# A change to a kernel

A Trainium2 kernel in raw Bass. Each change is traced through the code before it is run; then its result is given, and at the end why.

## The inputs

From the reference program:

~~~python
kernel_name = 'mk_decoder_postln_d4_seqx_r8_2b7f1e'
~~~

The reference program's inputs, by name, type and shape:

~~~text
x: float32 [8, 56, 256]
ctx_512: float32 [8, 1500, 64]
L0_attn_Wq: float32 [256, 2048]
L0_attn_Wk: float32 [256, 1024]
L0_attn_Wv: float32 [256, 1024]
L0_attn_Wg: float32 [256, 8]
L0_attn_Wc: float32 [2048, 256]
L0_attn_bc: float32 [256]
L0_xattn_Wq: float32 [2048, 256]
L0_xattn_w_kc_q: float32 [16, 128, 192]
L0_xattn_w_kc_kv: float32 [16, 128, 64]
L0_xattn_W_qr: float32 [16, 192, 64]
L0_xattn_W_kr: float32 [16, 64, 64]
L0_xattn_Wo: float32 [256, 2048]
L0_ffn_w_router: float32 [256, 128]
L0_ffn_w_gate: float32 [256, 1024]
L0_ffn_w_up: float32 [256, 1024]
L0_ffn_w_down: float32 [128, 256]
L0_ffn_amplitudes: float32 [128, 8, 2]
L0_ffn_expert_scale: float32 [128]
L0_ffn_shared_w_gate: float32 [256, 256]
L0_ffn_shared_w_up: float32 [256, 256]
L0_ffn_shared_w_down: float32 [256, 256]
L1_attn_q_weight: float32 [256, 256]
L1_attn_k_weight: float32 [256, 256]
L1_attn_v_weight: float32 [256, 256]
L1_attn_o_weight: float32 [256, 256]
L1_attn_q_bias: float32 [256]
L1_attn_k_bias: float32 [256]
L1_attn_v_bias: float32 [256]
L1_attn_o_bias: float32 [256]
L1_xattn_Wq: float32 [256, 256]
L1_xattn_Wkv_expand: float32 [512, 64]
L1_xattn_Wout: float32 [256, 256]
L1_ffn_router_w: float32 [16, 256]
L1_ffn_router_bias: float32 [16]
L1_ffn_Wu: float32 [16, 256, 128]
L1_ffn_Wg: float32 [16, 256, 128]
L1_ffn_Wd: float32 [16, 128, 256]
L1_ffn_Su: float32 [1, 256, 256]
L1_ffn_Sg: float32 [1, 256, 256]
L1_ffn_Sd: float32 [1, 256, 256]
L2_attn_q_w: float32 [256, 256]
L2_attn_kv_w: float32 [128, 256]
L2_attn_c_w: float32 [256, 256]
L2_xattn_Wq: float32 [2048, 256]
L2_xattn_w_kc_q: float32 [16, 128, 192]
L2_xattn_w_kc_kv: float32 [16, 128, 64]
L2_xattn_W_qr: float32 [16, 192, 64]
L2_xattn_W_kr: float32 [16, 64, 64]
L2_xattn_Wo: float32 [256, 2048]
L2_ffn_gate_w: float32 [8, 256]
L2_ffn_w_gate: float32 [8, 128, 256]
L2_ffn_w_up: float32 [8, 128, 256]
L2_ffn_w_down: float32 [8, 256, 128]
L2_ffn_sh_gate: float32 [256, 256]
L2_ffn_sh_up: float32 [256, 256]
L2_ffn_sh_down: float32 [256, 256]
L2_ffn_se_gate_w: float32 [1, 256]
L3_attn_norm_w: float32 [256]
L3_attn_wq: float32 [2048, 256]
L3_attn_wk: float32 [2048, 256]
L3_attn_wv: float32 [2048, 256]
L3_attn_wo: float32 [256, 2048]
L3_attn_qA: float32 [16, 256]
L3_attn_qB: float32 [2048, 16]
L3_attn_kA: float32 [16, 256]
L3_attn_kB: float32 [2048, 16]
L3_attn_vA: float32 [16, 256]
L3_attn_vB: float32 [2048, 16]
L3_attn_oA: float32 [16, 2048]
L3_attn_oB: float32 [256, 16]
L3_xattn_Wq: float32 [2048, 256]
L3_xattn_w_kc_q: float32 [16, 128, 192]
L3_xattn_w_kc_kv: float32 [16, 128, 64]
L3_xattn_W_qr: float32 [16, 192, 64]
L3_xattn_W_kr: float32 [16, 64, 64]
L3_xattn_Wo: float32 [256, 2048]
L3_ffn_router_w: float32 [8, 256]
L3_ffn_wg: float32 [8, 256, 176]
L3_ffn_wu: float32 [8, 256, 176]
L3_ffn_wd: float32 [8, 176, 256]
L3_ffn_sg: float32 [256, 352]
L3_ffn_su: float32 [256, 352]
L3_ffn_sd: float32 [352, 256]
~~~

## The kernel

This version passes the check below. Parts that the changes do not touch are left out, as marked.

~~~python
import concourse.bass as bass
from concourse import mybir
from contextlib import ExitStack
F32 = mybir.dt.float32
ALU = mybir.AluOpType
ACT = mybir.ActivationFunctionType
AX = mybir.AxisListType
B, T, D = 8, 56, 256
TP = 64
NT = B * T
J = B // 2
KT = D // 128
L, LC, LT = 1500, 64, 12
LP = L // LT
# ... lines 15 to 17 left out
        self.handle = handle
        self.base = 0
        self.n = 0
    def next(self):
        self.n += 1
        return self.handle, 1
    def at(self, k):
        return self.base + k
    def last(self):
        return self.base + self.n
class Core:
    def __init__(self, nc, ctx, dram):
# ... lines 30 to 34 left out
        self.ctx_pos = sb("ctx_pos", [LP, J, LT, 2, LC])
        self.ctx_feat = sb("ctx_feat", [128, J, L])
        self.ident = sb("ident", [128, 128])
# ... lines 38 to 45 left out
        self.ps = ctx.enter_context(nc.psum_tensor("ps", [128, 8, 512], F32))
        self.loaded = {}
        self.shared, self.taken = [], 0
    def at(self, off, n, parts=128):
        assert off + n <= ARENA, (off, n)
        return self.arena[0:parts, off:off + n]
    def sem(self, name):
        return Sem(self.ctx.enter_context(self.nc.semaphore(name)))
    def stage_sem(self):
        if self.taken == len(self.shared):
            self.shared.append(self.sem("stage_%d" % self.taken))
        self.taken += 1
        sem = self.shared[self.taken - 1]
        sem.base, sem.n = sem.base + sem.n, 0
        return sem
    def load(self, eng, group, items):
        if group not in self.loaded:
            self.loaded[group] = self.sem("load_" + group)
# ... lines 64 to 66 left out
class Stage:
# ... lines 68 to 77 left out
    def sem(self, what):
        return self.c.stage_sem()
# ... lines 80 to 100 left out
def norm_scalar(c, s, act, last):
# ... lines 102 to 105 left out
    if not last:
        act.wait_ge(s.x_turned.handle, s.x_turned.at(1))
        c.nc.scalar.copy(c.x_feat[:, 0, :, :], c.ps[:, 2, :].rearrange("p (b t) -> p b t", b=B)).then_inc(*s.act_chain.next())
        act.wait_ge(s.act_chain.handle, s.act_chain.last())
def norm_tensor(c, s, pe, last):
    if last:
        return
    for j in range(J):
        pe.wait_ge(s.x_normed.handle, s.x_normed.at(j + 1))
        for k in range(KT):
            t = c.nc.tensor.transpose(c.ps[:, 2 + k, j * 128:(j + 1) * 128],
                                      c.x_tok[:, j, k * 128:(k + 1) * 128], c.ident[:])
    t.then_inc(*s.x_turned.next())
def norm_store(c, s, sp, out):
    rows = out.rearrange("(j h) t d -> h t j d", h=2)
    sp.wait_ge(s.x_normed.handle, s.x_normed.at(J))
    stored = s.sem("stored")
    for h in range(2):
        sp.dma_start(rows[h], c.x_tok[h * TP:h * TP + T, :, :]).then_inc(stored.handle, 16)
# ... lines 125 to 131 left out
def L0_LOADS(c):
    flat = lambda a: a.rearrange("p a b n -> p (a b n)")
    return [("L0_start", [("x_feat", flat(c.x_feat[:])), ("L0a_Wk", c.at(4096, 2048)), ("L0a_Wg", c.at(12288, 16)),
                          ("L0a_after", c.at(12304, 128)), ("L0a_tri", c.at(12688, T))]),
            ("L0_queries", [("L0a_Wq", c.at(0, 4096))]),
            ("context", [("ctx", c.ctx_pos[:].rearrange("p j l h d -> p (j l h d)")),
                         ("ctx_cos", c.at(32256, LT * LC, LP)), ("ctx_sin", c.at(32256 + LT * LC, LT * LC, LP))]),
            ("L0_values", [("L0a_Wv", c.at(6144, 2048))]),
            ("L0_rest", [("ident", c.ident[:]), ("L0a_half", c.at(12432, 256)), ("L0a_causal", c.at(12744, T)),
                         ("L0a_bc", c.at(12800, D)), ("x_tok", c.x_tok[:].rearrange("p j d -> p (j d)")),
                         ("L0a_Wc", c.at(8192, 4096)), ("heads8", c.heads8[:]), ("heads16", c.heads16[:])])]
def l0_attention(c, prefetch):
# ... lines 144 to 169 left out
    cos, sin = c.at(32256, LT * LC, LP), c.at(32256 + LT * LC, LT * LC, LP)
    flipped = c.at(32256 + 2 * LT * LC, LT * 2 * LC, LP).rearrange("p (l h d) -> p l h d", l=LT, h=2)
    rotated = s.sem("rotated")
    projected = s.sem("projected")
    out_act = s.sem("copied_act")
    out_dve = s.sem("copied_dve")
    padded = s.sem("padded")
    gates_in, lg_exp, lg_in, lg_ln, masked_in = (s.sem(x) for x in ("gates", "lg_exp", "lg_in", "lg_ln", "masked"))
    diffs, gate_exp, gate_in = s.sem("diffs"), s.sem("gate_exp"), s.sem("gate_in")
    scored, squared, a_in, summed, rs_in, diag_in, spread_mm, rn_in, weighed, y_in, projected_y = (
        s.sem(x) for x in ("scored", "squared", "a_in", "summed", "rs_in", "diag_in", "spread_mm", "rn_in",
                           "weighed", "y_in", "projected_y"))
    banks = [("k", g) for g in range(GH)] + [("q", h) for h in range(2 * GH)] + [("v", i) for i in range(2 * J)]
    banks += [("context", i) for i in range(J * LT // 4)]
# ... lines 184 to 186 left out
    def copied(eng, n):
        if n >= 0:
            done = out_act if n % 2 else out_dve
            eng.wait_ge(done.handle, done.at(n // 2 + 1))
    def copy_out(n):
        kind, i = banks[n]
        bank = c.ps[:, 2 + n % 6, :]
# ... lines 194 to 197 left out
        if kind == "context":
            j, g = i // (LT // 4), i % (LT // 4)
            return c.ctx_feat[:, j, g * 4 * LP:(g + 1) * 4 * LP], bank[:, 0:4 * LP]
        return v[:, i // 2, (i % 2) * 512:(i % 2 + 1) * 512], bank
    with nc.Block(no_gpsimd_drain=True) as block:
# ... lines 203 to 209 left out
        def _(pool):
# ... lines 211 to 218 left out
            for g in range(GH):
# ... lines 220 to 222 left out
                for h in range(2):
                    nc.gpsimd.tensor_tensor(diag[g % 2][:, h], c.ident[0:2 * T, 0:2 * T].unsqueeze(1).broadcast_to([2 * T, J, 2 * T]),
                                            rsum[:, :, h].unsqueeze(2).broadcast_to([2 * T, J, 2 * T]), ALU.mult).then_inc(*diag_in.next())
        @block.tensor
        def _(pe):
# ... lines 228 to 233 left out
            for n, (kind, i) in enumerate(banks):
# ... lines 235 to 238 left out
                if kind == "context":
                    pe.wait_ge(rotated.handle, rotated.at(i // (LT // 4) + 1))
                    for l in range(4):
                        m = nc.tensor.transpose(c.ps[:, 2 + n % 6, l * LP:(l + 1) * LP],
                                                c.ctx_pos[:, i // (LT // 4), i % (LT // 4) * 4 + l, :, :], c.ident[0:LP, 0:LP])
# ... lines 244 to 276 left out
            def sums(g):
                pe.wait_ge(a_in.handle, a_in.at(g + 1))
# ... lines 279 to 322 left out
        def _(act):
# ... lines 324 to 329 left out
            for n in range(1, NB, 2):
                act.wait_ge(projected.handle, projected.at(n + 1))
                nc.scalar.copy(*copy_out(n)).then_inc(*out_act.next())
# ... lines 333 to 338 left out
            def squares(g):
                act.wait_ge(scored.handle, scored.at(g + 1))
                if g >= 2:
                    act.wait_ge(a_in.handle, a_in.at(g - 1))
                nc.scalar.activation(square[g % 2], c.ps[:, 6 + g % 2, 0:NT], ACT.Square, scale=HD ** -0.5).then_inc(*squared.next())
            squares(0)
            for g in range(GH):
# ... lines 346 to 348 left out
                for h in range(2):
                    if g > 0:
                        act.wait_ge(y_in.handle, y_in.at(2 * g - 1 + h))
                    nc.scalar.copy(rnorm[:, h], c.ps[:, 4 + h, 0:NT]).then_inc(*rn_in.next())
            norm_scalar(c, s, act, False)
        @block.vector
        def _(dve):
# ... lines 356 to 374 left out
            for n in range(0, NB, 2):
                dve.wait_ge(projected.handle, projected.at(n + 1))
                nc.vector.tensor_copy(*copy_out(n)).then_inc(*out_dve.next())
                if n in ROTATE_AT:
# ... lines 379 to 383 left out
                    co = cos.rearrange("p (l o d) -> p l o d", l=LT, o=1).broadcast_to([LP, LT, 2, LC])
                    sn = sin.rearrange("p (l o d) -> p l o d", l=LT, o=1).broadcast_to([LP, LT, 2, LC])
                    for lo, hi in ((0, LC // 2), (LC // 2, 0)):
                        nc.vector.tensor_tensor(flipped[:, :, :, lo:lo + LC // 2], x[:, :, :, hi:hi + LC // 2],
                                                sn[:, :, :, lo:lo + LC // 2], ALU.mult).then_inc(*s.dve_chain.next())
# ... lines 389 to 400 left out
            def weights(g):
# ... lines 402 to 404 left out
                nc.vector.tensor_tensor(a[g % 2].rearrange("p (j r t) -> p j r t", j=J, r=2),
                                             square[g % 2].rearrange("p (j r t) -> p j r t", j=J, r=2),
                                             g4[:, g].broadcast_to([128, J, 2, T]), ALU.mult).then_inc(*a_in.next())
# ... lines 408 to 445 left out
X_AT = {"Wqr": 0, "Wkr": 3072, "Wq": 4096, "kcq": 8192, "kckv": 11264, "Wo": 12288, "QZ": 16384, "CT": 19968,
        "C": 23616, "Z": 25664, "buf": 27712, "rope": 36000, "PT": 0, "P": 6144, "RB": 12288}
X3_AT = {"Wq": 4096, "kcq": 8192, "Wqr": 24100, "Wkr": 36424, "kckv": 0, "Wo": 12288, "QZ": 16384, "CT": 19968,
         "C": 27648, "Z": 1024, "buf": 29696, "PT": 0, "P": 6144, "RB": 12288}
HALF = NH * T // 2
SPLIT = UNITS // 2
def cross_attention(c, name, o, rope, now, prefetch):
# ... lines 453 to 456 left out
        tab = c.at(o["rope"], 4 * T, DH).rearrange("p (i t) -> p i t", i=4)
    else:
        wqT = c.at(o["Wq"], 4096).rearrange("p (h n) -> p h n", h=NH)
        kcqT = c.at(o["kcq"], 4096, DH).rearrange("p (e h m) -> p e h m", e=2, h=NH)
    wqr = c.at(o["Wqr"], 3072, 64).rearrange("p (h q) -> p h q", h=NH)
    wkr = c.at(o["Wkr"], 1024, 64).rearrange("p (h d) -> p h d", h=NH)
    kckv = c.at(o["kckv"], 1024).rearrange("p (h d) -> p h d", h=NH)
    wo = c.at(o["Wo"], 4096).rearrange("p (h n) -> p h n", h=NH)
    q2 = c.at(o["QZ"], J * NH * T).rearrange("p (j h t) -> p j h t", j=J, h=NH)
    cm = c.at(o["C"], 2048).rearrange("p (h n) -> p h n", h=8)
    z = c.at(o["Z"], 2048, DH).rearrange("p (h e d) -> p h e d", h=NH, e=2)
    buf = o["buf"]
    qhk = [c.at(buf + i * NT, NT) for i in range(2)]
    prod = [[c.at(buf + (2 + 4 * n + i) * NT, NT, DH) for i in range(4)] for n in range(2)]
    rot = [[c.at(buf + (10 + 2 * n + i) * NT, NT, DH) for i in range(2)] for n in range(4)]
# ... lines 472 to 478 stand in the diff
    peak = c.sb_small[:, 24:32].rearrange("p (i k) -> p i k", k=2)
    sc = [c.ps[:, 3 * e:3 * e + 3, 0:4 * LP] for e in range(2)]
    wide_mm, wide_in = s.sem("wide_mm"), s.sem("wide_in")
    kz_mm, kz_in, fold_mm, fold_in = s.sem("kz_mm"), s.sem("kz_in"), s.sem("fold_mm"), s.sem("fold_in")
    hk_mm, hk_in, big_mm, prod_in, rot_in, lat_mm, lat_in = (
# ... lines 484 to 499 stand in the diff
        return [(0, 0, 0, 128), (1, 1, 0, 128)] if u < SPLIT else [(1, 0, 0, 128), (0, 1, 0, 128)]
    def placed(i):
        return 2 * (i + 1) + 2 * ((i + UNITS - SPLIT) // UNITS)
    with nc.Block(no_gpsimd_drain=True) as block:
        @block.sync
        def _(sp):
            for group, items in now:
                c.load(sp, group, items)
            sp.wait_ge(wide_in.handle, wide_in.at(8))
            sp.wait_ge(lat_in.handle, lat_in.at(4 * NH // 2))
            prefetch(sp)
        @block.gpsimd
        def _(pool):
            nc.gpsimd.memset(ctxT[:, :, HALF:HALF + TP - T], 0.0).then_inc(*padded.next())
# ... lines 514 to 522 left out
            for i in range(NU - 1):
                j, u = i // UNITS, i % UNITS
                pool.wait_ge(kept.handle, kept.at(i + 1))
                for r, e, lo, hi in parts(u):
                    rows, at = slice(r * 64, (r + 1) * 64), 128 * u - HALF * (r ^ e)
                    nc.gpsimd.tensor_copy(ctxT[rows, 2 * j + e, at + lo:at + hi], held[i % 2][rows, lo:hi]).then_inc(*ct_in.next())
            pool.wait_ge(ct_in.handle, ct_in.last())
        @block.tensor
        def _(pe):
# ... lines 532 to 589 left out
                for k in range(KT):
                    for h in range(4 * g, 4 * g + 4):
                        at = k * 256 + (h % 4) * 64
                        m = nc.tensor.matmul(c.ps[:, 4 + g % 2, at:at + 64], wqT[:, h, k * 128:(k + 1) * 128],
                                             kz[g % 2][:, h % 4, :], start=True, stop=True)
                m.then_inc(*fold_mm.next())
            def folded(p):
                pe.wait_ge(fold_in.handle, fold_in.at(p // 2 + 1))
                if p >= 2:
                    pe.wait_ge(lat_in.handle, lat_in.at(4 * (p - 1)))
                for k in range(KT):
                    m = nc.tensor.matmul(c.ps[:, 6 + p % 2, 0:NT], fold[p // 2 % 2][:, k, 2 * (p % 2):2 * (p % 2) + 2, :],
                                         c.x_feat[:, k, :, 0:T], start=(k == 0), stop=(k == KT - 1))
                m.then_inc(*lat_mm.next())
            def score(i, k):
# ... lines 605 to 613 stand in the diff
                    m = nc.tensor.matmul(sc[e][:, k, :], q[e * 64:(e + 1) * 64],
                                         c.ctx_feat[e * 64:(e + 1) * 64, j, k * 4 * LP:(k + 1) * 4 * LP],
                                         start=True, stop=True)
                    if k == 1 and e == 0:
                        m.then_inc(*scored_two.next())
                    if k == 2:
                        m.then_inc(*scored[e].next())
            if rope:
                wide(0)
                for h in range(NH + 2):
                    if h < NH:
                        first(h)
                    if h % 2 == 1 and h < 15:
                        if h == 3:
                            arrived("_last")
# ... lines 629 to 642 left out
                for t in range(8):
                    if t == 4:
                        arrived("_last")
                    wide(t)
                    if 1 <= t <= 4:
                        fold_kz(t - 1)
                    if t == 2:
                        arrived("_next")
                    if 2 <= t <= 5:
                        fold_wq(t - 2)
                    if 3 <= t <= 6:
                        folded(2 * (t - 3))
                        folded(2 * (t - 3) + 1)
            pe.wait_ge(wide_in.handle, wide_in.at(8))
            pe.wait_ge(lat_in.handle, lat_in.at(4 * NH // 2))
# ... lines 658 to 688 stand in the diff
                for e in range(2):
                    pe.wait_ge(exped[e].handle, exped[e].at(NU))
                pe.wait_ge(ct_in.handle, ct_in.at(placed(min(UNITS * (j + 1), NU - 1) - 1)))
                if j == J - 1:
                    pe.wait_ge(ct_last.handle, ct_last.at(2))
                pe.wait_ge(padded.handle, padded.at(1))
                for h in range(8):
                    for e in range(2):
                        m = nc.tensor.matmul(c.ps[e * 64:(e + 1) * 64, j // 2, (j % 2) * D:(j % 2 + 1) * D],
                                             ctxT[:, 2 * j + e, h * T:h * T + TP], cm[:, h, :],
                                             start=h == 0 and j % 2 == 0, stop=h == 7, skip_group_check=True)
                if j % 2 == 1:
                    m.then_inc(*s.y_done.next())
# ... lines 702 to 724 stand in the diff
            norm_tensor(c, s, pe, False)
        @block.scalar
        def _(act):
            nc.scalar.activation(c.warm[:], c.eps[:], ACT.Exp).then_inc(*s.act_chain.next())
            def place(p):
                act.wait_ge(lat_mm.handle, lat_mm.at(p + 1))
                for r in range(2):
                    for e in range(2):
                        nc.scalar.copy(q2[e * 64:(e + 1) * 64, :, (2 * p + r + 8 * e) % NH, :],
                                       valid(c.ps[r * 64:(r + 1) * 64, 6 + p % 2, 0:NT])[:, e::2, :]).then_inc(*lat_in.next())
            if rope:
                for h in range(NH + 2):
                    if h < NH:
                        act.wait_ge(hk_mm.handle, hk_mm.at(h + 1))
                        if h >= 2:
                            act.wait_ge(big_mm.handle, big_mm.at(2 * (h - 1)))
                        nc.scalar.copy(qhk[h % 2], c.ps[:, 2 + h % 2, 0:NT]).then_inc(*hk_in.next())
                    if h % 2 == 1 and h >= 3:
                        place(h // 2 - 1)
            else:
                for t in range(6):
                    if t < 4:
                        act.wait_ge(kz_mm.handle, kz_mm.at(t + 1))
                        if t >= 2:
                            act.wait_ge(fold_mm.handle, fold_mm.at(t - 1))
                        nc.scalar.copy(kz[t % 2].rearrange("p h d -> p (h d)"), c.ps[:, 2 + t % 2, 0:256]).then_inc(*kz_in.next())
                    if t >= 2:
                        place(2 * (t - 2))
                        place(2 * (t - 2) + 1)
            def exp(i, e):
                act.wait_ge(lowered[e].handle, lowered[e].at(i + 1))
                if i == 0:
                    act.wait_ge(wide_in.handle, wide_in.at(8))
# ... lines 758 to 780 stand in the diff
            def wide_out(n):
                dve.wait_ge(wide_mm.handle, wide_mm.at(n + 1))
                kind, g = steps[n]
                if kind == "Z":
                    nc.vector.tensor_copy(z[:, 4 * g:4 * g + 4, :, :].rearrange("p h e d -> p (h e d)"),
                                          c.ps[0:DH, n % 2, :]).then_inc(*wide_in.next())
                else:
                    nc.vector.tensor_copy(cm[:, 2 * g:2 * g + 2, :].rearrange("p h n -> p (h n)"),
                                          c.ps[:, n % 2, :]).then_inc(*wide_in.next())
            if rope:
                wide_out(0)
                for h in range(NH):
                    if h % 2 == 0 and h < 14:
                        wide_out(h // 2 + 1)
                    if h >= 2:
# ... lines 796 to 810 left out
                        nc.vector.tensor_copy(fold[g % 2].rearrange("p k h d -> p (k h d)"), c.ps[:, 4 + g % 2, :]).then_inc(*fold_in.next())
            def rowmax(i):
                dve.wait_ge(scored_two.handle, scored_two.at(i + 1))
                nc.vector.tensor_reduce(peak[:, i % 4, 0:1], sc[0][:, 0:2, :], AX.XY, ALU.max).then_inc(*maxed.next())
                dve.wait_ge(scored[0].handle, scored[0].at(i + 1))
                nc.vector.tensor_reduce(peak[:, i % 4, 1:2], sc[0][:, 2, :], AX.X, ALU.max).then_inc(*maxed.next())
                dve.wait_ge(maxed.handle, maxed.at(2 * (i + 1)))
                nc.vector.tensor_reduce(low[:, i % 4, 0:1], peak[:, i % 4, :], AX.X, ALU.max,
                                        negate=True).then_inc(*lowered[0].next())
                dve.wait_ge(scored[1].handle, scored[1].at(i + 1))
                nc.vector.tensor_reduce(low[:, i % 4, 1:2], sc[1], AX.XY, ALU.max, negate=True).then_inc(*lowered[1].next())
            def invert(i, e):
                dve.wait_ge(exped[e].handle, exped[e].at(i + 1))
                nc.vector.reciprocal(inv[:, i % 4, e:e + 1], total[:, i % 4, e:e + 1]).then_inc(*recip[e].next())
            def divide(i, e):
# ... lines 826 to 835 stand in the diff
                    dve.wait_ge(ct_in.handle, ct_in.at(placed(i - 2)))
                nc.vector.tensor_copy(held[i % 2], c.ps[:, 6, 0:128]).then_inc(*kept.next())
            def keep_last(i):
                j, u = i // UNITS, i % UNITS
                dve.wait_ge(pv_mm.handle, pv_mm.at(i + 1))
                for r, e, lo, hi in parts(u):
                    rows, at = slice(r * 64, (r + 1) * 64), 128 * u - HALF * (r ^ e)
                    nc.vector.tensor_copy(ctxT[rows, 2 * j + e, at + lo:at + hi],
                                          c.ps[rows, 6, lo:hi]).then_inc(*ct_last.next())
            def normalise(i, e):
                invert(i, e)
                divide(i, e)
            for i in range(NU + 1):
                if i < NU:
                    rowmax(i)
                    normalise(i, 0)
# ... lines 852 to 858 stand in the diff
            dve.wait_ge(ct_last.handle, ct_last.last())
            norm_vector(c, s, dve, False)
class Experts:
    def __init__(self, cols, experts, top, chunks, gate_tiles, gate, up, down, downs, router, spread, extra):
        self.cols, self.experts, self.top, self.chunks = cols, experts, top, chunks
        self.hidden, self.gate, self.up, self.down, self.downs = gate_tiles, gate, up, down, downs
        self.router, self.spread, self.extra = router, spread, extra
def feed_forward(c, name, f, now, prefetch, store=None, meanwhile=None):
    nc, s = c.nc, Stage(c, name)
    kind, E, last = name[:2], f.experts, store is not None
    wg = c.at(f.gate, KT * f.hidden).rearrange("p (k n) -> p k n", k=KT)
    wu = c.at(f.up, KT * f.hidden).rearrange("p (k n) -> p k n", k=KT)
    wd = c.at(f.down, f.downs * D).rearrange("p (h n) -> p h n", n=D)
    wr = c.at(f.router, KT * f.cols).rearrange("p (k n) -> p k n", k=KT)
    W = 16384
# ... lines 874 to 884 left out
    logits, expin, exped, comb_in, comb_t, combT_in = (
        s.sem(x) for x in ("logits", "expin", "exped", "comb_in", "comb_t", "combT_in"))
    gu_mm, bc_mm, silu_in, hid_in, down_mm, padded = (
        s.sem(x) for x in ("gu_mm", "bc_mm", "silu_in", "hid_in", "down_mm", "padded"))
# ... lines 889 to 893 left out
    with nc.Block(no_gpsimd_drain=True) as block:
# ... lines 895 to 910 left out
        def _(pe):
# ... lines 912 to 951 left out
            for j in range(J):
                t = nc.tensor.transpose(c.ps[:, 7, j * 128:(j + 1) * 128], comb[:, j, :], c.ident[:])
# ... lines 954 to 966 left out
        def _(act):
            act.wait_ge(expin.handle, expin.at(1))
            nc.scalar.activation(ex, ex, ACT.Exp).then_inc(*exped.next())
            act.wait_ge(exped.handle, exped.last())
            if f.cols > E:
                act.wait_ge(expin.handle, expin.at(2))
                nc.scalar.activation(small[:, 24:28].rearrange("p (j o) -> p j o", j=J),
                                          c.ps[:, 7, 0:J * f.cols].rearrange("p (j e) -> p j e", j=J)[:, :, E:E + 1],
                                          ACT.Exp, scale=-1.0).then_inc(*exped.next())
                act.wait_ge(exped.handle, exped.last())
# ... lines 977 to 985 left out
        def _(dve):
# ... lines 987 to 1037 left out
            dve.wait_ge(exped.handle, exped.at(1))
# ... lines 1039 to 1068 left out
            if f.cols > E:
                dve.wait_ge(exped.handle, exped.at(2))
# ... lines 1071 to 1083 left out
class SmallHeads:
    def __init__(self, c, s, base, hd, scale, mask, v_at=None):
# ... lines 1086 to 1097 left out
        self.pT = c.at(o + 4096, 2048).rearrange("p (i e g q) -> p i e g q", i=4, e=2, g=2)
# ... lines 1099 to 1103 left out
        (self.scored, self.shifted, self.exped, self.turned, self.t_act, self.ctx_mm, self.summed, self.ctx_in,
         self.ctx_t, self.ctxT_in, self.padded, self.q_in, self.k_in, self.v_in) = (s.sem(i) for i in range(14))
# ... lines 1106 to 1113 left out
    def tensor(self, pe, q_steps, k_steps, v_steps):
# ... lines 1115 to 1120 left out
        def scores(g):
            if g > 0:
                pe.wait_ge(self.shifted.handle, self.shifted.at(2 * g))
            k, m_ = divmod(2 * g, self.nm)
# ... lines 1125 to 1132 left out
        def turn(g):
            for i in range(4):
                pe.wait_ge(self.exped.handle, self.exped.at(2 * g + i // 2 + 1))
                if 4 * g + i >= 2:
                    pe.wait_ge(self.t_act.handle, self.t_act.at(4 * g + i - 1))
                for e in range(2):
                    for h in range(2):
                        t = nc.tensor.transpose(c.ps[:, 6 + i % 2, (2 * e + h) * 128:(2 * e + h + 1) * 128],
                                                self.p[:, i, e * 4 + 2 * h:e * 4 + 2 * h + 2, :], c.ident[:])
                t.then_inc(*self.turned.next())
        def context(g):
            if g == 0:
                pe.wait_ge(self.v_in.handle, self.v_in.at(v_steps))
            for i in range(4):
                pe.wait_ge(self.t_act.handle, self.t_act.at(4 * g + i + 1))
                for e in range(2):
                    k, m_ = divmod(2 * g + e, self.nm)
                    f = k * 128 + 32 * i + m_ * self.hd
                    for a in range(2):
                        for h in range(2):
                            m = nc.tensor.matmul(
                                c.ps[h * TP:(h + 1) * TP, a, :].rearrange("p (r n) -> p r n", r=2)[:, :, f:f + self.hd],
                                self.pT[:, i, e, a, h * TP:(h + 1) * TP],
# ... lines 1156 to 1160 left out
        for g in range(self.nm):
            turn(g)
# ... lines 1163 to 1166 left out
        for k in range(KT):
            for j in range(J):
                t = nc.tensor.transpose(c.ps[:, 6 + k, j * 128:(j + 1) * 128], self.ctx[:, j, k * 128:(k + 1) * 128],
                                        c.ident[:])
            t.then_inc(*self.ctx_t.next())
    def vector(self, dve):
        c, s, V = self.c, self.s, self.c.nc.vector
        dve.wait_ge(self.padded.handle, self.padded.at(self.pads))
        for g in range(self.nm):
# ... lines 1176 to 1191 left out
            for a in range(2):
                dve.wait_ge(self.exped.handle, self.exped.at(2 * g + a + 1))
# ... lines 1194 to 1207 left out
    def scalar(self, act):
        c, s, A = self.c, self.s, self.c.nc.scalar
        for g in range(self.nm):
            for a in range(2):
                act.wait_ge(self.shifted.handle, self.shifted.at(2 * g + a + 1))
                p = self.p[:, 2 * a:2 * a + 2, :, 0:T].rearrange("p i e t -> p (i e) t")
                A.activation(p, p, ACT.Exp, scale=self.scale).then_inc(*self.exped.next())
            for i in range(4):
# ... lines 1216 to 1218 left out
                A.copy(self.pT[:, i].rearrange("p e g q -> p (e g q)"), c.ps[:, 6 + i % 2, :]).then_inc(*self.t_act.next())
        for k in range(KT):
            act.wait_ge(self.ctx_t.handle, self.ctx_t.at(k + 1))
            A.copy(self.ctxT[:, k, :, :], c.ps[:, 6 + k, :].rearrange("p (b t) -> p b t", b=B)).then_inc(*self.ctxT_in.next())
# ... lines 1223 to 1234 left out
def quantise(c, s, dve, tm_in, tmax_in, src, res, cb, small, cb_in, done):
# ... lines 1236 to 1285 left out
    V.tensor_tensor(r3, r3, spread(sc), ALU.mult).then_inc(*done.next())
    dve.wait_ge(done.handle, done.last())
# ... lines 1288 to 1309 left out
def l1_attention(c, now, prefetch):
# ... lines 1311 to 1314 left out
    W = 15700
# ... lines 1316 to 1325 left out
    at = SmallHeads(c, s, W, 8, 8 ** -0.5, None)
    resP = at.p.rearrange("p i e t -> p (i e t)")[:, 0:1024].rearrange("p (k b t) -> p k b t", k=KT, b=B)
    cbP = at.p.rearrange("p i e t -> p (i e t)")[:, 1024:2048].rearrange("p (k b t) -> p k b t", k=KT, b=B)
    tm_in, tmax_in, cb_in, cbx_in, cbp_in, quant, wt_mm, wt_in, proj, got, vt_in, v_mm, resp_in = (
        s.sem(x) for x in ("tm_in", "tmax_in", "cb_in", "cbx_in", "cbp_in", "quant", "wt_mm", "wt_in", "proj", "got", "vt_in", "v_mm",
# ... lines 1331 to 1333 left out
    def spread_bias(act):
        nc.scalar.copy(cbx.rearrange("p (n l) -> p n l", l=CL),
                       cb.unsqueeze(2).broadcast_to([128, KT * CH, CL])).then_inc(*cbx_in.next())
    with nc.Block(no_gpsimd_drain=True) as block:
# ... lines 1338 to 1355 left out
        def _(pe):
            pe.wait_ge(c.loaded["L1_attn"].handle, 16 * c.expect["L1_attn"])
            for w_ in range(4):
                for k in range(KT):
                    for o in range(2):
                        t = nc.tensor.transpose(c.ps[:, 2 + w_, k * D + o * 128:k * D + (o + 1) * 128],
                                                wq4[:, 2 * w_ + o, k * 128:(k + 1) * 128], c.ident[:])
# ... lines 1363 to 1379 left out
            for g in range(4):
                for k in range(KT):
                    t = nc.tensor.transpose(c.ps[:, g // 2, (g % 2) * D + k * 128:(g % 2) * D + (k + 1) * 128],
                                            vT[:, k, 2 * g:2 * g + 2, :], c.ident[:])
# ... lines 1384 to 1399 left out
        def _(act):
            for w_ in range(4):
                act.wait_ge(wt_mm.handle, wt_mm.at(w_ + 1))
                nc.scalar.copy(wqT[:, w_].rearrange("p k n -> p (k n)"), c.ps[:, 2 + w_, :]).then_inc(*wt_in.next())
# ... lines 1404 to 1418 left out
            for i in range(2):
                for r in range(2):
                    nc.scalar.copy(at.v[r * TP:(r + 1) * TP, 2 * i:2 * i + 2, r, :],
# ... lines 1422 to 1427 left out
            nc.scalar.copy(cbP[:, :, :, 0:T].rearrange("p k b t -> p (k b) t"),
# ... lines 1429 to 1465 left out
def l1_cross(c, now, prefetch):
# ... lines 1467 to 1472 left out
    at = SmallHeads(c, s, 15360, 16, 0.25, mask, 0)
    proj = s.sem("proj")
    with nc.Block(no_gpsimd_drain=True) as block:
# ... lines 1476 to 1501 left out
        def _(act):
            act.wait_ge(at.padded.handle, at.padded.at(at.pads))
            for k in range(KT):
                act.wait_ge(proj.handle, proj.at(k + 1))
                nc.scalar.copy(at.q[:, k, :, 0:T], valid(c.ps[:, 2 + k, 0:NT])).then_inc(*at.q_in.next())
# ... lines 1507 to 1526 left out
def l2_attention(c, now, prefetch):
# ... lines 1528 to 1532 left out
    at = SmallHeads(c, s, 16384, 16, 0.25, mask)
    prod = [c.at(at.end + i * NT, NT) for i in range(2)]
    turned_k = [c.at(at.end + (2 + i) * NT, NT) for i in range(2)]
    proj, rotated = s.sem("proj"), s.sem("rotated")
    with nc.Block(no_gpsimd_drain=True) as block:
# ... lines 1538 to 1562 left out
        def _(act):
# ... lines 1564 to 1570 left out
            for i in range(2):
                for r in range(2):
                    nc.scalar.copy(at.v[r * TP:(r + 1) * TP, 2 * i:2 * i + 2, r, :],
# ... lines 1574 to 1600 left out
def l3_attention(c, now, prefetch):
# ... lines 1602 to 1610 left out
    W = 16384
# ... lines 1612 to 1617 left out
    pT = [c.at(W + 6272 + 256 * i, 256).rearrange("p (g q) -> p g q", g=2) for i in range(2)]
    small = c.at(W + 6784, 64)
    yT = [c.at(35400 + 512 * i, 512).rearrange("p (b t) -> p b t", b=B) for i in range(2)]
    ms_in, rms_in, h_in, h_t, hf_in, padded = (s.sem(x) for x in ("ms_in", "rms_in", "h_in", "h_t", "hf_in", "padded"))
    lora_mm, lora_in, v_mm, v_act = (s.sem(x) for x in ("lora_mm", "lora_in", "v_mm", "v_act"))
    squared, swapped, turned_in = (s.sem(x) for x in ("squared", "swapped", "turned_in"))
    q_mm, k_mm, prod_in, qk_in, scored, shifted, exped, p_in, turned, pt_in, y_mm, y_in, out_mm = (
        s.sem(x) for x in ("q_mm", "k_mm", "prod_in", "qk_in", "scored", "shifted", "exped", "p_in", "turned",
# ... lines 1626 to 1638 left out
    with nc.Block(no_gpsimd_drain=True) as block:
# ... lines 1640 to 1667 left out
        def _(pe):
            pe.wait_ge(c.loaded["L3_attn"].handle, 16 * c.expect["L3_attn"])
            def lora(n):
                i, r, at = lora_step(n)
                rows = slice(32 * i, 32 * i + 32)
                bank = c.ps[:, at, :]
                if i < 3:
                    m = nc.tensor.matmul(bank, Am[rows, i, (r // 4) * 128:(r // 4 + 1) * 128],
                                         Bm[rows, (r % 4) * 512:(r % 4 + 1) * 512], start=True, stop=True)
                else:
                    for e in range(2):
                        m = nc.tensor.matmul(bank[:, e * D:(e + 1) * D],
                                             Bm[rows, (2 * r + e) * 128:(2 * r + e + 1) * 128], oB[rows], start=True, stop=True)
# ... lines 1681 to 1683 left out
            for j in range(J):
                pe.wait_ge(h_in.handle, h_in.at(j + 1))
                for k in range(KT):
                    t = nc.tensor.transpose(c.ps[:, k, j * 128:(j + 1) * 128], hx[:, j, k * 128:(k + 1) * 128],
                                            c.ident[:])
# ... lines 1689 to 1710 left out
            def qk(h):
                for i, (weights, done) in enumerate(((wq, q_mm), (wk, k_mm))):
# ... lines 1713 to 1717 left out
                    m.then_inc(*done.next())
# ... lines 1719 to 1726 left out
            def turn(h):
                pe.wait_ge(p_in.handle, p_in.at(h + 1))
                if h > 0:
                    pe.wait_ge(pt_in.handle, pt_in.at(h))
                for g in range(2):
                    t = nc.tensor.transpose(c.ps[:, 5, g * 128:(g + 1) * 128], p[h % 2][:, 2 * g:2 * g + 2, :], c.ident[:])
                t.then_inc(*turned.next())
            def context(h):
# ... lines 1735 to 1737 left out
                for g in range(4):
                    for r in range(2):
                        m = nc.tensor.matmul(c.ps[:, 6 + r, g * T:(g + 1) * T],
                                             v[r * TP:r * TP + T, g, h * HD:(h + 1) * HD],
                                             pT[h % 2][r * TP:r * TP + T, g // 2, (g % 2) * TP:(g % 2) * TP + T],
# ... lines 1743 to 1753 left out
            for h in range(NH + 3):
                if h < NH:
                    qk(h)
                if 2 <= h <= NH + 1:
                    turn(h - 2)
# ... lines 1759 to 1766 left out
        def _(act):
# ... lines 1768 to 1775 left out
            for n in range(16):
                r, g = n // 4, n % 4
                act.wait_ge(v_mm.handle, v_mm.at(n + 1))
                nc.scalar.copy(v[:, g, r * 512:(r + 1) * 512], c.ps[:, v_bank(n), :]).then_inc(*v_act.next())
            def swap(h, i):
                done = k_mm if i else q_mm
                act.wait_ge(done.handle, done.at(h + 1))
                if h > 0:
                    act.wait_ge(qk_in.handle, qk_in.at(2 * h - 1 + i))
                for e in range(2):
                    lo, hi = e * 64, (1 - e) * 64
                    nc.scalar.copy(prod[2 * i + 1][lo:lo + 64], c.ps[hi:hi + 64, 2 + i, 0:NT]).then_inc(*swapped.next())
            for h in range(NH + 2):
# ... lines 1789 to 1791 left out
                if h >= 2:
# ... lines 1793 to 1796 left out
                    nc.scalar.copy(pT[g % 2].rearrange("p g q -> p (g q)"), c.ps[:, 5, 0:256]).then_inc(*pt_in.next())
                if 1 <= h <= NH:
                    g = h - 1
                    act.wait_ge(shifted.handle, shifted.at(g + 1))
                    nc.scalar.activation(p[g % 2][:, :, 0:T], p[g % 2][:, :, 0:T], ACT.Exp, scale=HD ** -0.5).then_inc(*exped.next())
                if h >= 2:
# ... lines 1803 to 1806 left out
                    for r in range(2):
                        nc.scalar.copy(yT[g % 2].rearrange("p (a r e) t -> p r a e t", r=2, e=2)[:, r, :, :, 0:T],
# ... lines 1809 to 1811 left out
        def _(dve):
# ... lines 1813 to 1858 left out
            def divide(h):
                dve.wait_ge(exped.handle, exped.at(h + 1))
# ... lines 1861 to 1909 left out
        nothing = lambda sp: None
# ... lines 1911 to 1951 left out
def lay_out(i, np):
# ... lines 1953 to 1957 left out
    def rows(w, n=128):
# ... lines 1959 to 1967 left out
    out["ctx"] = np.ascontiguousarray(ctx.reshape(J, 2, LP, LT, LC).transpose(2, 0, 3, 1, 4).reshape(LP, -1))
    out["ident"] = np.eye(128, dtype=np.float32)
# ... lines 1970 to 1978 left out
    out["ctx_cos"] = np.ascontiguousarray(co.reshape(LP, LT * LC))
    out["ctx_sin"] = np.ascontiguousarray((si * sgn).reshape(LP, LT * LC))
# ... lines 1981 to 1984 left out
    out["L0a_bc"] = rows(f("L0_attn_bc"))
# ... lines 1986 to 2017 left out
    out["L1f_bias"] = rows(f("L1_ffn_router_bias"))
# ... lines 2019 to 2038 left out
    out["L1a_ob"] = rows(f("L1_attn_o_bias"))
# ... lines 2040 to 2084 left out
~~~

## The check

Each version is built for the chip and then run in the instruction-level simulator with its race detector on. The run must end, and the outputs must be finite and agree with the reference within bounds. A version can fail by a data race, a semaphore race, a deadlock, NaN or inf, wrong values, a read of memory that it has not written, or a refusal by the build. The simulator fills memory that was never written with NaN and refuses most reads of bytes that still belong to an earlier tile. The race detector takes semaphore waits and drains, with what follows from them, as order. Queue order serves between TensorE's matmuls and transposes, except in the row-tile case below; on another engine it does not order a compute instruction's write after an earlier compute instruction's read, whatever the distance. It also counts as data races, when nothing orders them, two engines on one PSUM bank and 32-partition quadrant, reads included; two matmuls from different row tiles of one tiling mode into one bank and quadrant; and two Pool instructions in which different Q7 cores both read or both write the same 16 partitions, the cores being counted from each operand's start partition. A wait on an engine's compute instruction covers its earlier compute instructions. Most reads of SBUF or PSUM bytes last written under another tensor's name are refused, padding included.

## Change 1, to the kernel above

~~~diff
--- before.py
+++ after.py
@@ -472,7 +472,7 @@
     kz = [c.at(buf + 256 * i, 256).rearrange("p (h d) -> p h d", h=4) for i in range(2)]
     fold = [c.at(buf + 512 + 512 * i, 512).rearrange("p (k h d) -> p k h d", k=KT, h=4) for i in range(2)]
     ctxT = c.at(o["CT"], B * (HALF + TP - T)).rearrange("p (b q) -> p b q", b=B)
-    pT = [c.at(o["PT"] + i * LT * 256, LT * 256, LP).rearrange("p (l e q) -> p l e q", l=LT, e=2) for i in range(2)]
+    pT = [c.at(o["PT"] + i * LT * 256, LT * 256, LP).rearrange("p (r s q) -> p r s q", r=2, q=64) for i in range(2)]
     probs = [[c.at(o["P"] + (2 * i + e) * L, L) for e in range(2)] for i in range(2)]
     held = [c.at(o["RB"] + 128 * i, 128) for i in range(2)]
     low, total, inv = (c.sb_small[:, 8 * n:8 * n + 8].rearrange("p (i e) -> p i e", e=2) for n in range(3))
@@ -484,16 +484,18 @@
         s.sem(x) for x in ("hk_mm", "hk_in", "big_mm", "prod_in", "rot_in", "lat_mm", "lat_in"))
     scored, lowered, exped, recip, normed = (
         [s.sem(x + "_%d" % e) for e in range(2)] for x in ("scored", "lowered", "exped", "recip", "normed"))
-    scored_two, maxed, turned_a, turned_b, a_in, b_in, late_in, pv_mm, kept, ct_in, ct_last = (
-        s.sem(x) for x in ("maxed", "lowered", "turned_a", "turned_b", "a_in", "b_in", "late_in", "pv_mm", "kept", "ct_in", "ct_last"))
+    scored_two, maxed, turned_lo, turned_hi, d_in, a_in, pv_mm, kept, ct_in, ct_last = (
+        s.sem(x) for x in ("scored_two", "maxed", "turned_lo", "turned_hi", "d_in", "a_in", "pv_mm", "kept", "ct_in", "ct_last"))
     padded = s.sem("padded")
     NU = J * UNITS
     steps = ([("Z", 0), ("Z", 1), ("C", 0), ("Z", 2), ("C", 1), ("Z", 3), ("C", 2), ("C", 3)] if rope else
              [("Z", 0), ("Z", 1), ("Z", 2), ("Z", 3), ("C", 0), ("C", 1), ("C", 2), ("C", 3)])
     def z_step(h):
         return steps.index(("Z", h // 4)) + 1
-    def turn_bank(i, e, k):
-        return (3 + k if i == NU - 1 else k) if e else (7, 7, 6)[k]
+    def turn_bank(i, k, r):
+        if i == NU - 1:
+            return ((2, 3), (4, 7), (6, 5))[k][r]
+        return ((0, 1), (2, 7), (6, 5))[k][r]
     def parts(u):
         if u == SPLIT:
             return [(0, 0, 0, 64), (1, 1, 0, 64), (0, 1, 64, 128), (1, 0, 64, 128)]
@@ -605,9 +607,10 @@
                 if i > 0 and k == 0:
                     for e in range(2):
                         pe.wait_ge(exped[e].handle, exped[e].at(i))
-                if i > 1:
-                    done, n = (late_in, 2 * (i - 2) + k) if k else (b_in, i - 1)
-                    pe.wait_ge(done.handle, done.at(n))
+                if i > 1 and k < 2:
+                    pe.wait_ge(d_in.handle, d_in.at(2 * (i - 2) + 1 + k))
+                if i > 1 and k == 2:
+                    pe.wait_ge(a_in.handle, a_in.at(4 * (i - 2) + 3))
                 j, u = i // UNITS, i % UNITS
                 q = q2[:, j, :, :].rearrange("p h t -> p (h t)")[:, u * 128:(u + 1) * 128]
                 for e in range(2):
@@ -658,31 +661,34 @@
             if not rope:
                 for k in range(3):
                     score(0, k)
-            def turn(i, e, k):
+            def turn(i, k):
                 if k == 0:
-                    pe.wait_ge(normed[e].handle, normed[e].at(i + 1))
-                if e == 0 and k == 0 and i > 0:
-                    pe.wait_ge(a_in.handle, a_in.at(3 * i - 1))
-                if e == 0 and k == 1:
-                    pe.wait_ge(a_in.handle, a_in.at(3 * i + 1))
-                if e == 0 and k == 2 and i > 0:
-                    pe.wait_ge(kept.handle, kept.at(i))
-                if e == 1 and k == 0 and i < NU - 1:
-                    pe.wait_ge(exped[0].handle, exped[0].at(i + 2))
-                for l in range(4):
-                    p = probs[i % 2][e][:, (4 * k + l) * LP:(4 * k + l + 1) * LP]
-                    m = nc.tensor.transpose(c.ps[0:LP, turn_bank(i, e, k), l * 128:(l + 1) * 128], p, c.ident[:])
-                m.then_inc(*(turned_b if e else turned_a).next())
+                    for e in range(2):
+                        pe.wait_ge(normed[e].handle, normed[e].at(i + 1))
+                    if i < NU - 1:
+                        pe.wait_ge(exped[0].handle, exped[0].at(i + 2))
+                if k == 2:
+                    if i > 0:
+                        pe.wait_ge(kept.handle, kept.at(i))
+                    if i < NU - 1:
+                        pe.wait_ge(exped[1].handle, exped[1].at(i + 2))
+                for n in range(8):
+                    e, l = divmod(8 * k + n, LT)
+                    for r in range(2):
+                        rows = slice(r * 64, (r + 1) * 64)
+                        m = nc.tensor.transpose(c.ps[0:LP, turn_bank(i, k, r), n * 64:(n + 1) * 64],
+                                                probs[i % 2][e][rows, l * LP:(l + 1) * LP], c.ident[rows, rows])
+                        if n == 7:
+                            m.then_inc(*(turned_hi if r else turned_lo).next())
             def weigh(i):
                 j, u = i // UNITS, i % UNITS
-                pe.wait_ge(a_in.handle, a_in.at(3 * (i + 1)))
-                pe.wait_ge(b_in.handle, b_in.at(i + 1))
-                pe.wait_ge(late_in.handle, late_in.at(2 * (i + 1)))
+                pe.wait_ge(a_in.handle, a_in.at(4 * (i + 1)))
+                pe.wait_ge(d_in.handle, d_in.at(2 * (i + 1)))
                 y = c.ps[:, 6, :]
                 for l in range(LT):
                     for r, e, lo, hi in parts(u):
                         m = nc.tensor.matmul(y[r * 64:(r + 1) * 64, lo:hi], c.ctx_pos[:, j, l, e, :],
-                                             pT[i % 2][:, l, e, lo:hi], start=(l == 0 and lo == 0),
+                                             pT[i % 2][:, lo // 64:hi // 64, LT * e + l, :], start=(l == 0 and lo == 0),
                                              stop=(l == LT - 1), skip_group_check=True)
                 m.then_inc(*pv_mm.next())
             def project(j):
@@ -702,23 +708,16 @@
             for i in range(1, NU):
                 for k in range(3):
                     score(i, k)
-                turn(i - 1, 0, 0)
                 if i >= 2:
                     weigh(i - 2)
-                turn(i - 1, 0, 1)
                 for k in range(3):
-                    turn(i - 1, 1, k)
-                turn(i - 1, 0, 2)
-            turn(NU - 1, 0, 0)
-            pe.wait_ge(b_in.handle, b_in.at(NU - 1))
+                    turn(i - 1, k)
+            pe.wait_ge(d_in.handle, d_in.at(2 * (NU - 1)))
             project(0)
             weigh(NU - 2)
-            turn(NU - 1, 0, 1)
             project(1)
             for k in range(3):
-                turn(NU - 1, 1, k)
-            turn(NU - 1, 0, 2)
-            pe.wait_ge(late_in.handle, late_in.at(2 * (NU - 1)))
+                turn(NU - 1, k)
             project(2)
             weigh(NU - 1)
             project(3)
@@ -758,23 +757,20 @@
                 nc.scalar.activation(probs[i % 2][e].rearrange("p (k l) -> p k l", k=3), sc[e],
                                      ACT.Exp, bias=low[:, i % 4, e:e + 1],
                                      accum_out=total[:, i % 4, e:e + 1]).then_inc(*exped[e].next())
-            def copy_turned(i, e, k):
-                done = turned_b if e else turned_a
+            def copy_turned(i, k, r):
+                done = turned_hi if r else turned_lo
                 act.wait_ge(done.handle, done.at(3 * i + k + 1))
-                nc.scalar.copy(pT[i % 2][:, 4 * k:4 * k + 4, e, :],
-                               c.ps[0:LP, turn_bank(i, e, k), :].rearrange("p (l q) -> p l q", l=4)).then_inc(
-                                   *(late_in if e else a_in).next())
+                nc.scalar.copy(pT[i % 2][:, r, 8 * k:8 * k + 8, :],
+                               c.ps[0:LP, turn_bank(i, k, r), :].rearrange("p (s q) -> p s q", s=8)).then_inc(*a_in.next())
             for i in range(NU + 1):
-                if i >= 1:
-                    copy_turned(i - 1, 0, 0)
                 if i < NU:
                     exp(i, 0)
                     exp(i, 1)
                 if i >= 1:
-                    copy_turned(i - 1, 0, 1)
+                    copy_turned(i - 1, 1, 0)
                     copy_turned(i - 1, 1, 1)
-                    copy_turned(i - 1, 1, 2)
-                    copy_turned(i - 1, 0, 2)
+                    copy_turned(i - 1, 2, 1)
+                    copy_turned(i - 1, 2, 0)
             norm_scalar(c, s, act, False)
         @block.vector
         def _(dve):
@@ -826,10 +822,11 @@
                 dve.wait_ge(recip[e].handle, recip[e].at(i + 1))
                 nc.vector.tensor_scalar(probs[i % 2][e], probs[i % 2][e], inv[:, i % 4, e:e + 1], None,
                                         ALU.mult).then_inc(*normed[e].next())
-            def copy_turned(i):
-                dve.wait_ge(turned_b.handle, turned_b.at(3 * i + 1))
-                nc.vector.tensor_copy(pT[i % 2][:, 0:4, 1, :],
-                                      c.ps[0:LP, turn_bank(i, 1, 0), :].rearrange("p (l q) -> p l q", l=4)).then_inc(*b_in.next())
+            def copy_turned(i, r):
+                done = turned_hi if r else turned_lo
+                dve.wait_ge(done.handle, done.at(3 * i + 1))
+                nc.vector.tensor_copy(pT[i % 2][:, r, 0:8, :],
+                                      c.ps[0:LP, turn_bank(i, 0, r), :].rearrange("p (s q) -> p s q", s=8)).then_inc(*d_in.next())
             def keep(i):
                 dve.wait_ge(pv_mm.handle, pv_mm.at(i + 1))
                 if i >= 2:
@@ -852,7 +849,8 @@
                 if i >= 2:
                     keep(i - 2)
                 if i >= 1:
-                    copy_turned(i - 1)
+                    copy_turned(i - 1, 0)
+                    copy_turned(i - 1, 1)
                 if i < NU:
                     normalise(i, 1)
             keep_last(NU - 1)
~~~

### Trace

1. Hunks in order.
   - `pT` becomes `p (r s q)`, with r=2, s=24, q=64; the arena range is the same.
   - Semaphores: `turned_a/b`, `b_in`, `late_in` go; `turned_lo/hi` and `d_in` come; `a_in` is recounted. Eleven become ten.
   - `turn_bank(i, k, r)` is a new map.
   - `score` gets new waits for i > 1.
   - `turn(i, k)` makes sixteen 64-row transposes into two banks.
   - `weigh` gets new counts and a new `pT` operand.
   - The PE main loop is reordered and its tail waits on `d_in`.
   - ACT `copy_turned(i, k, r)` runs four times per trip, after both exps.
   - DVE `copy_turned(i, r)` runs twice per trip.

2. Layout. `e, l = divmod(8 * k + n, LT)` gives slot s = 12e + l. k=0 gives s 0..7 (e=0), k=1 gives s 8..15 (e=0 l 8..11, then e=1 l 0..3), k=2 gives s 16..23. Eight 64-column blocks fill 512 fp32, one bank. The copies put bank (k, r) into `pT[i % 2][:, r, 8k:8k+8, :]`. `weigh` reads `pT[i % 2][:, lo // 64:hi // 64, LT * e + l, :]`: for 0..128 that is [125, 2, 64], for 64..128 it is r=1. Query column r*64+q is the row that was transposed, so the values match. DVE writes s 0..7 and ACT writes s 8..23 for both r on 125 partitions, so nothing unwritten is read. The output [64, 128] against a [2, 64] moving operand has equal counts; `folded` also pairs a flat output with a multi-dimensional operand.

3. Is the transpose legal? Input `probs[i % 2][e][rows, ...]` is [64, 125], identity is `c.ident[rows, rows]` on the same start partition 0 or 64, and the output is [125, 64] fp32 from partition 0. K=64 at row 64 with an output from column tile 0 has the geometry of `score`, with K=64 and 128 output partitions. The diagonal identity block is a true identity. Legal by the positions.

4. Row tiles. The Trainium skill's page on PSUM says that different row tiles must not write one bank at the same time. Scores: e=0 (tile 0) writes banks 0,1,2; e=1 (tile 64) writes 3,4,5. Turns: r=0 writes 0,2,6; r=1 writes 1,7,5. Within a turn the pairs differ in bank. The cross case is bank 1: `score(i+1, 1)` by tile 0, then `turn(i, 0)` r=1. The turn first waits `exped[0].at(i + 2)`, which is exp(i+1, 0), and that depends on finished scores. In the other direction, `score(i, 1)` waits `d_in.at(2 * (i - 2) + 2)`, the DVE copy of bank 1. For i=2 that is d_in 2, the r=1 copy of trip 0. Closed both ways.

5. Other banks for `score(i)`. k=0 needs bank 0: d_in 2(i-2)+1, the r=0 copy. Bank 3 is covered by `exped[e].at(i)`. k=2 needs banks 2 and 5: ACT order is (1,0) bank 2, (1,1) bank 7, (2,1) bank 5, (2,0) bank 6, so `a_in.at(4 * (i - 2) + 3)` covers 2, 7 and 5. Bank 6 may still be read, but score does not touch it.

6. Other banks for `turn(i)`. k=1 writes bank 2, free after exp(i+1, 0), and bank 7, last read by ACT in copy(i-1, 1, 1). Does a wait cover that? exp(i+1, 0) is in ACT trip i+1, while the copies of i-1 ran in trip i; a wait on a later ACT instruction covers them. k=2 writes bank 5 after `exped[1].at(i + 2)` and bank 6 after `kept.at(i)`, which is keep(i-1). DVE's row maximum of banks 3..5 precedes `lowered[1]` and so precedes that exp.

7. Bank 6 cycle: turn(i,2,0), ACT copy, weigh(i) after `a_in.at(4 * (i + 1))`, DVE keep(i), turn(i+1, 2). Each link has its wait. For i=0, bank 6 held the lat product; `lat_in` was waited before the loop.

8. Is there a deadlock in a middle trip, i=10?
   - PE: score(10), weigh(8), turn(9). weigh(8) needs a_in 36 and d_in 18, from ACT and DVE trips 9.
   - turn(9,0) needs normed[1] 10, at the end of DVE trip 9, and exped[0] 11, first in ACT trip 10, after rowmax(10).
   - turn(9,2) needs kept 9, keep(8) in DVE trip 10, before that trip's `copy_turned`; it needs pv_mm 9, already issued.
   - ACT trip 10 does both exps before copies of 9, so `exped[1]` does not depend on turn(9).
   - DVE's copies of 9 need only turn(9,0).
   No cycle.

9. Tail. UNITS is left out; with 16*56/128 it would be 7, NU=28. After the loop, `d_in.at(2 * (NU - 1))` means banks 0 and 1 of NU-2 are copied; `project(0)` writes bank 0 after `exped[e].at(NU)`. weigh(NU-2) waits all a_in of NU-2, freeing banks 2, 7, 5, 6. Then turn(NU-1) writes (2,3), (4,7), (6,5). Bank 4 is r=0 after score's tile 64: exped[1] at NU orders it. Bank 6 waits kept NU-1, which is keep(NU-2) in DVE trip NU, before its copies. DVE copies banks 2,3 and ACT 4,7,5,6 by the same map. `project(2)` takes bank 1, now untouched by the last turn, so the dropped `late_in` wait has no object there. Between project(0) and project(1) only bank 6 is written, and turns start in banks 2 to 7, so accumulation bits in banks 0 and 1 survive.

10. Reuse of SBUF. ACT and DVE write `pT[i % 2]` after turned counts of turn(i), issued after weigh(i-2). exp(i) rewrites `probs[i % 2]`; ACT trip i-1 waited both `turned_lo` and `turned_hi` at 3(i-2)+3, so both row tiles' reads are done. `divide` follows that exp.

11. Semaphores. `turned_lo` is raised three times per i by r=0 only, `turned_hi` by r=1 only; `at(3 * i + k + 1)` fits. a_in rises four per trip on ACT only, d_in two on DVE only. `Stage.sem` ignores the name and takes the next shared handle with base updated, so one fewer only shifts handles. Printed lines leave no use of the removed names; lines 532 to 589 and 629 to 642 are not shown.

12. Weighing. No fault was found. The riskiest new access is the r=1 transpose into bank 1 beside scores of the other row tile, closed by `exped[0].at(i + 2)` and the `d_in` wait in `score`. The forecast is that it passes, with some doubt over unseen lines.

Verdict before the run: it passes the check (chance of passing: 86 in 100).

### Result

The version passed the check. It also gave the right result on a Trainium2 chip.

## Why change 1 passed

A near version failed with a data race:

~~~text
PsumBankConflict: PSUM bank conflict (core 0): PE WRITE(ps) and the earlier PE WRITE(ps) both use PSUM bank 7, partitions 0-31, and nothing orders them: the earlier instruction is PE instruction #533 and engine PE is only synchronized with PE instructions through #526. PSUM collision: two Tensor Engine matmuls from different row tiles (stationary operands at SBUF partitions 0 and 64, tiling mode 64x128) write the same PSUM bank quadrant (partitions 0-124 and 0-124) without ordering. The PE array runs different row tiles of one tiling mode concurrently; on trn2 this is NRT error 1004 (PSUM_COLLISION) at 4 or more fp32 columns per matmul and silently wrong sums at 1-2 columns.
[cut]
~~~

From that version to this one (the hunks that bear on the fault; 6 others are left out):

~~~diff
--- before.py
+++ after.py
@@ -493,6 +493,8 @@
     def z_step(h):
         return steps.index(("Z", h // 4)) + 1
-    def turn_bank(i, e, k):
-        return (3 + k if i == NU - 1 else k) if e else (7, 7, 6)[k]
+    def turn_bank(i, k, r):
+        if i == NU - 1:
+            return ((2, 3), (4, 7), (6, 5))[k][r]
+        return ((0, 1), (2, 7), (6, 5))[k][r]
     def parts(u):
         if u == SPLIT:
@@ -606,7 +608,8 @@
                     for e in range(2):
                         pe.wait_ge(exped[e].handle, exped[e].at(i))
-                if i > 1:
-                    done, n = (late_in, 2 * (i - 2) + k) if k else (b_in, i - 1)
-                    pe.wait_ge(done.handle, done.at(n))
+                if i > 1 and k < 2:
+                    pe.wait_ge(d_in.handle, d_in.at(2 * (i - 2) + 1 + k))
+                if i > 1 and k == 2:
+                    pe.wait_ge(a_in.handle, a_in.at(4 * (i - 2) + 3))
                 j, u = i // UNITS, i % UNITS
                 q = q2[:, j, :, :].rearrange("p h t -> p (h t)")[:, u * 128:(u + 1) * 128]
@@ -659,32 +662,32 @@
                 for k in range(3):
                     score(0, k)
-            def turn(i, e, k):
+            def turn(i, k):
                 if k == 0:
-                    pe.wait_ge(normed[e].handle, normed[e].at(i + 1))
-                if e == 0 and k == 0 and i > 0:
-                    pe.wait_ge(a_in.handle, a_in.at(3 * i - 1))
-                if e == 0 and k == 1:
-                    pe.wait_ge(a_in.handle, a_in.at(3 * i + 1))
-                if e == 0 and k == 2 and i > 0:
-                    pe.wait_ge(kept.handle, kept.at(i))
-                if e == 1 and k == 0 and i < NU - 1:
-                    pe.wait_ge(exped[0].handle, exped[0].at(i + 2))
-                for l in range(4):
-                    p = probs[i % 2][e][:, (4 * k + l) * LP:(4 * k + l + 1) * LP]
+                    for e in range(2):
+                        pe.wait_ge(normed[e].handle, normed[e].at(i + 1))
+                    if i < NU - 1:
+                        pe.wait_ge(exped[0].handle, exped[0].at(i + 2))
+                if k == 2:
+                    if i > 0:
+                        pe.wait_ge(kept.handle, kept.at(i))
+                    if i < NU - 1:
+                        pe.wait_ge(exped[1].handle, exped[1].at(i + 2))
+                for n in range(8):
+                    e, l = divmod(8 * k + n, LT)
                     for r in range(2):
                         rows = slice(r * 64, (r + 1) * 64)
-                        m = nc.tensor.transpose(c.ps[0:LP, turn_bank(i, e, k), l * 128 + r * 64:l * 128 + (r + 1) * 64],
-                                                p[rows], c.ident[rows, rows])
-                m.then_inc(*(turned_b if e else turned_a).next())
+                        m = nc.tensor.transpose(c.ps[0:LP, turn_bank(i, k, r), n * 64:(n + 1) * 64],
+                                                probs[i % 2][e][rows, l * LP:(l + 1) * LP], c.ident[rows, rows])
+                        if n == 7:
+                            m.then_inc(*(turned_hi if r else turned_lo).next())
             def weigh(i):
                 j, u = i // UNITS, i % UNITS
-                pe.wait_ge(a_in.handle, a_in.at(3 * (i + 1)))
-                pe.wait_ge(b_in.handle, b_in.at(i + 1))
-                pe.wait_ge(late_in.handle, late_in.at(2 * (i + 1)))
+                pe.wait_ge(a_in.handle, a_in.at(4 * (i + 1)))
+                pe.wait_ge(d_in.handle, d_in.at(2 * (i + 1)))
                 y = c.ps[:, 6, :]
                 for l in range(LT):
                     for r, e, lo, hi in parts(u):
                         m = nc.tensor.matmul(y[r * 64:(r + 1) * 64, lo:hi], c.ctx_pos[:, j, l, e, :],
-                                             pT[i % 2][:, l, e, lo:hi], start=(l == 0 and lo == 0),
+                                             pT[i % 2][:, lo // 64:hi // 64, LT * e + l, :], start=(l == 0 and lo == 0),
                                              stop=(l == LT - 1), skip_group_check=True)
                 m.then_inc(*pv_mm.next())
~~~

The change splits each 128-row transpose into two 64-row transposes, from `probs[i % 2][e][rows, ...]` with `rows` starting at partition 0 or 64. Those are two row tiles. The Trainium skill's page on PSUM says different row tiles must not access one bank at the same time, and the check does not take queue order as order across row tiles of one tiling mode in one bank and quadrant. The message states the same rule.

The near version sent both halves to `turn_bank(i, e, k)`, at columns `l * 128 + r * 64`. For e=0, k=0 or 1 that is bank 7. The message names bank 7, stationary operands at partitions 0 and 64, and outputs on partitions 0-124, which is LP = 125. The pair is likely the r=0 and r=1 transposes of one turn; the message gives only PE #533 and synchronization through #526.

Here `return ((0, 1), (2, 7), (6, 5))[k][r]`, and `((2, 3), (4, 7), (6, 5))` for the last trip, give each half its own bank. The remaining meetings across row tiles have waits. Bank 1 is shared with `score`'s e=0 matmul, kept apart by `exped[0].at(i + 2)` one way and `d_in.at(2 * (i - 2) + 1 + k)` the other. Bank 4 in the last turn follows `exped[e].at(NU)`. The kernel before the change transposed all 128 rows with `c.ident[:]`, so its turns had no row tiles.

The trace in hindsight. The forecast was right. Step 9 gives the wrong reason for the dropped `late_in` wait: the last turn did not use bank 1 before the change either, and the old wait guarded the copy of bank 1 from turn NU-2, which `d_in.at(2 * (NU - 1))` now covers. Step 4 decided it: it set the r=0 banks 0, 2, 6 against the r=1 banks 1, 7, 5, found each pair distinct, and closed bank 1 against `score` both ways. Step 9 covered bank 4 of the last turn. The near version fails on what step 4 tested, two row tiles in one bank. The pass, and the right result on the chip, settle the doubts on legality in step 3, on deadlock in step 8 and on the tail in step 9. Step 9 inferred UNITS as 7 and NU as 28, with the line of UNITS left out, though its argument does not need the values. Step 11 left open the unprinted lines, and the build and run show no stale name there.

To carry over. When a full-height TensorE transpose or matmul is split into halves starting at partitions 0 and 64, check that the two halves write different PSUM banks, and that every other row tile using those banks is separated by a semaphore wait, since queue order does not serve there.
